# Pair- and group-interleaved DRAM layouts for the two scratch tensors, with the loads and stores that use them

A Trainium2 kernel in raw Bass, reviewed for correctness before it was run.

## The reference

~~~python
import numpy as np
import jax
import jax.numpy as jnp
def _softmax(x, axis=-1):
    return jax.nn.softmax(x, axis=axis)
def _gelu(x):
    return jax.nn.gelu(x, approximate=True)
def _silu(x):
    return jax.nn.silu(x)
def _sigmoid(x):
    return jax.nn.sigmoid(x)
def _layernorm(x, axis=-1, eps=1e-05):
    m = jnp.mean(x, axis=axis, keepdims=True)
    v = jnp.var(x, axis=axis, keepdims=True)
    return (x - m) / jnp.sqrt(v + eps)
def _scatter_add(tgt, idx, src, axis=0):
    return tgt.at[idx].add(src)
def _segment_sum(src, seg, n):
    return jax.ops.segment_sum(src, seg, n)
kernel_name = 'mk_adj_preln_d2_adj_r2_c015ac'
def setup_inputs(seed: int=0):
    np.random.seed(seed)
    _w = jnp.asarray
    def _rec_inputs():
        import jax
        import jax.numpy as jnp
        _gk = jax.random.key(seed)
        x = 7.22e-05 + 1 * jax.random.normal(jax.random.fold_in(_gk, 1), (64, 128, 512), jnp.float32)
        _w = (1.0 + jnp.arange(128, dtype=jnp.float32)) ** (-0.5)
        _w = _w / _w.mean()
        _pij = jnp.clip(0.015625 * _w[:, None] * _w[None, :], 0.0, 1.0)
        _a = jax.random.uniform(jax.random.fold_in(_gk, 2), (64, 128, 128)) < _pij
        _a = jnp.logical_or(_a, jnp.swapaxes(_a, -1, -2))
        _a = jnp.logical_or(_a, jnp.eye(128, dtype=bool))
        _af = _a.astype(jnp.float32)
        _af = _af * jax.random.uniform(jax.random.fold_in(_gk, 3), (64, 128, 128), jnp.float32, 0.05, 4.42607)
        adj = _af
        return (x, adj)
    x, adj = _rec_inputs()
    def _L0_gnn_setup():
        import jax, jax.numpy as jnp
        import numpy as np
        NUM_HEADS = 16
        key = jax.random.key(seed)
        ks = jax.random.split(key, 7)
        B, N, D = (16, 256, 512)
        return {'x': jax.random.normal(ks[0], (B, N, D), dtype=jnp.float32), 'spatial_encoding': jax.random.normal(ks[1], (B, N, N), dtype=jnp.float32), 'edge_encoding': jax.random.normal(ks[2], (B, N, N), dtype=jnp.float32), 'Wq': jax.random.normal(ks[3], (D, D), dtype=jnp.float32) * D ** (-0.5), 'Wk': jax.random.normal(ks[4], (D, D), dtype=jnp.float32) * D ** (-0.5), 'Wv': jax.random.normal(ks[5], (D, D), dtype=jnp.float32) * D ** (-0.5), 'Wo': jax.random.normal(ks[6], (D, D), dtype=jnp.float32) * D ** (-0.5)}
    _L0_gnn_all = _L0_gnn_setup()
    _L0_gnn_in = {k: v for k, v in _L0_gnn_all.items() if k in ('Wq', 'Wk', 'Wv', 'Wo')}
    del _L0_gnn_all
    def _L1_gnn_setup():
        import jax, jax.numpy as jnp
        import numpy as np
        B, N, H, E = (64, 256, 512, 4)
        BN_EPS = 1e-05
        key = jax.random.key(seed)
        ks = jax.random.split(key, 6)
        x = jax.random.normal(ks[0], (B, N, H), dtype=jnp.float32)
        adj = jax.random.uniform(ks[1], (B, N, N), dtype=jnp.float32)
        stdv = 1.0 / np.sqrt(H)
        expert_w = jax.random.uniform(ks[2], (E, H, H), minval=-stdv, maxval=stdv, dtype=jnp.float32)
        r_std = 1.0 / np.sqrt(H)
        router_w = jax.random.uniform(ks[3], (H, E), minval=-r_std, maxval=r_std, dtype=jnp.float32)
        router_b = jax.random.uniform(ks[4], (E,), minval=-r_std, maxval=r_std, dtype=jnp.float32)
        bn_gamma = jnp.ones((E, H), dtype=jnp.float32)
        bn_beta = jnp.zeros((E, H), dtype=jnp.float32)
        return {'x': x, 'adj': adj, 'router_w': router_w, 'router_b': router_b, 'expert_w': expert_w, 'bn_gamma': bn_gamma, 'bn_beta': bn_beta}
    _L1_gnn_all = _L1_gnn_setup()
    _L1_gnn_in = {k: v for k, v in _L1_gnn_all.items() if k in ('router_w', 'router_b', 'expert_w', 'bn_gamma', 'bn_beta')}
    del _L1_gnn_all
    return {'x': x, 'adj': adj, 'L0_gnn_Wq': _L0_gnn_in['Wq'], 'L0_gnn_Wk': _L0_gnn_in['Wk'], 'L0_gnn_Wv': _L0_gnn_in['Wv'], 'L0_gnn_Wo': _L0_gnn_in['Wo'], 'L1_gnn_router_w': _L1_gnn_in['router_w'], 'L1_gnn_router_b': _L1_gnn_in['router_b'], 'L1_gnn_expert_w': _L1_gnn_in['expert_w'], 'L1_gnn_bn_gamma': _L1_gnn_in['bn_gamma'], 'L1_gnn_bn_beta': _L1_gnn_in['bn_beta']}
def reference(x, adj, L0_gnn_Wq, L0_gnn_Wk, L0_gnn_Wv, L0_gnn_Wo, L1_gnn_router_w, L1_gnn_router_b, L1_gnn_expert_w, L1_gnn_bn_gamma, L1_gnn_bn_beta):
    import jax
    import jax.numpy as jnp
    def _L0_gnn_ref(x, spatial_encoding, edge_encoding, Wq, Wk, Wv, Wo):
        import jax, jax.numpy as jnp
        import numpy as np
        NUM_HEADS = 16
        B, N, D = x.shape
        H = NUM_HEADS
        hd = D // H
        scale = D ** (-0.5)
        def split_heads(t):
            return t.reshape(B, N, H, hd).transpose(0, 2, 1, 3)
        q = split_heads(x @ Wq.T)
        k = split_heads(x @ Wk.T)
        v = split_heads(x @ Wv.T)
        bias = (spatial_encoding + edge_encoding)[:, None]
        a = jnp.einsum('bhnd,bhmd->bhnm', q, k) * scale + bias
        row_nonzero = jnp.any(a != 0, axis=-1, keepdims=True)
        a = jnp.where(row_nonzero, a, -jnp.inf)
        p = jax.nn.softmax(a, axis=-1)
        p = jnp.where(jnp.isnan(p), 0.0, p)
        o = jnp.einsum('bhnm,bhmd->bhnd', p, v)
        o = o.transpose(0, 2, 1, 3).reshape(B, N, D)
        return o @ Wo.T
    def _L1_gnn_ref(x, adj, router_w, router_b, expert_w, bn_gamma, bn_beta):
        import jax, jax.numpy as jnp
        import numpy as np
        B, N, H, E = (64, 256, 512, 4)
        BN_EPS = 1e-05
        scores = x.mean(axis=1) @ router_w + router_b
        top1 = jnp.argmax(scores, axis=-1)
        n_exp = expert_w.shape[0]
        W = expert_w[top1]
        support = jnp.einsum('bnh,bhk->bnk', x, W)
        out = jnp.einsum('bnm,bmk->bnk', adj, support)
        s = jax.ops.segment_sum(out.sum(axis=1), top1, num_segments=n_exp)
        ss = jax.ops.segment_sum((out * out).sum(axis=1), top1, num_segments=n_exp)
        cnt = jax.ops.segment_sum(jnp.ones_like(top1, dtype=out.dtype), top1, num_segments=n_exp) * out.shape[1]
        cnt = jnp.maximum(cnt, 1.0)[:, None]
        mean = s / cnt
        var = ss / cnt - mean * mean
        m = mean[top1][:, None, :]
        inv = jax.lax.rsqrt(var[top1][:, None, :] + BN_EPS)
        y = (out - m) * inv * bn_gamma[top1][:, None, :] + bn_beta[top1][:, None, :]
        return jax.nn.relu(y)
    h = jnp.maximum(_layernorm(x, axis=-1), 0.0)
    x = x + _L0_gnn_ref(h, adj, adj, L0_gnn_Wq, L0_gnn_Wk, L0_gnn_Wv, L0_gnn_Wo)
    h = jnp.maximum(_layernorm(x, axis=-1), 0.0)
    x = x + _L1_gnn_ref(h, adj, L1_gnn_router_w, L1_gnn_router_b, L1_gnn_expert_w, L1_gnn_bn_gamma, L1_gnn_bn_beta)
    return x
_drawn_inputs = setup_inputs
def setup_inputs(seed=0):
    import zlib
    import numpy as np
    out = dict(_drawn_inputs(seed))
    spreads = {'L1_gnn_bn_gamma': (1.0, 0.2), 'L1_gnn_bn_beta': (0.0, 0.1)}
    factors = {'L0_gnn_Wq': 3.431, 'L0_gnn_Wk': 3.379}
    for name, (base, spread) in spreads.items():
        noise = np.random.default_rng([zlib.crc32(name.encode()), seed]).standard_normal(out[name].shape)
        drawn = base * np.exp(spread * noise) if base else spread * noise
        out[name] = jnp.asarray(drawn.astype(out[name].dtype))
    for name, factor in factors.items():
        out[name] = (out[name] * factor).astype(out[name].dtype)
    return out
~~~

## The kernel before

This version passed the check below.

Parts that the change does not touch are left out, as marked.

~~~python
from contextlib import ExitStack
import concourse.bass as bass
from concourse import mybir
F32 = mybir.dt.float32
F32R = mybir.dt.float32r
I32 = mybir.dt.int32
ALU = mybir.AluOpType
ACT = mybir.ActivationFunctionType
X = mybir.AxisListType.X
HEADS = 16
EPS = 1e-5
def wait(engine, semaphore, value):
    if not isinstance(value, int) or value > 0:
        engine.wait_ge(semaphore, value)
def exact_product(nc, out, a_hi, a_lo, b_hi, b_lo):
    terms = [t for k in range(len(a_hi)) for t in ((a_hi[k], b_hi[k]), (a_hi[k], b_lo[k]), (a_lo[k], b_hi[k]))]
    for n, (a, b) in enumerate(terms):
        last = nc.tensor.matmul(out, a, b, start=(n == 0), stop=(n == len(terms) - 1))
    return last
def keep_clock_up(nc, pe, out, ident, transposes):
    with pe.Fori(0, transposes // 4):
        for _ in range(4):
# ... lines 23 to 31 left out
def attention_layer(nc, ctx, sem, ident, x, adj, weights, x1_dram, expert_w, shared):
    w_hi, w_raw, w_raw_loaded, ew_hi_ready, ew_split, x1_in, x1_loaded = shared
    B, N, D = x.shape
    PAIRS = B // 2
    KC = D // 128
    R = 4
    C = HEADS // R
    HD = D // HEADS
    STEPS = 2 * C
    SCALE = float(D) ** -0.5
    STACKS = 16 * 3 * R
    PROBT_SLOTS = 8
    def sb(name, shape, dt=F32):
        return ctx.enter_context(nc.sbuf_tensor(name, shape, dt))
    def ps(name, shape):
        return ctx.enter_context(nc.psum_tensor(name, shape, F32))
    w_lo = sb("w_lo", [N, 4, KC, D], F32R)
    x_in, h = x1_in[:, 0:2], x1_in[:, 2:4]
    hT_hi = sb("hT_hi", [128, KC, 2, N], F32R)
    hT_lo = sb("hT_lo", [128, KC, 2, N], F32R)
    Q_LO, Q_HI, K_HI, K_LO = range(4)
# ... lines 53 to 59 left out
    o_lo = sb("o_lo", [128, C, N], F32R)
    x_res = sb("x_res", [N, 2, D])
    adj_in = sb("adj_in", [N, 2, N])
    adj2 = sb("adj2", [N, 2, N])
# ... lines 64 to 97 left out
    x1_ready = sem("x1_ready")
    x1_stored = [sem("x1_stored0"), sem("x1_stored1")]
    half_ready = sem("half_ready")
    PE_ORDER = """S0 T6' H1' O0'
# ... lines 102 to 108 left out
    ACT_ORDER = """H1' C6' E0
# ... lines 110 to 116 left out
    DVE_ORDER = """R7' L0 H1' B0
# ... lines 118 to 121 left out
                   R4 Q3 L5 B5
                   L6 R5 X1' B6
                   O0 R6 L7 H0 B7"""
    POOL_ORDER = "P7' D1' P0 P1 P2 P3 G P4 D0 P5 P6"
    SP_ORDER = "X K1' J Z1' Y0' Z0 K0 Y1'"
    AHEAD = {"sp": dict(X=2, J=1, K=1), "pe": dict(Q=1, V=1, H=2), "act": dict(Q=1, V=1, H=2, A=2),
             "dve": dict(Q=1, H=2, N=2, M=2), "pool": dict(G=2, D=1)}
    START = {("act", -2): "U0 A0 A1 H0", ("act", -1): "H1' U1 U2 Q0 Q1 U3 Q2 Q3 A0 A1 V0 H0",
             ("dve", -2): "N0 N1 M U0 H0", ("dve", -1): "H1' U1 U2 N0 N1 Q0 Q1 U3 M Q2 Q3 H0",
             ("sp", 0): "X K1' J Z1' Y0' Z0 W K0 Y1'",
             ("sp", PAIRS - 1): "K1' F Z1' Y0' Z0 Y1'",
             ("act", PAIRS): "C6' F0 C7' O1' F1", ("dve", PAIRS): "R7' F0 X0' O1' X1' F1"}
    Q_BANK, V_BANK, O_BANK, H_BANK = (2, 1, 0, 2), (2, 0), (1, 1), (1, 2)
    def tokens(engine, order, i):
        for t in (START.get((engine, i), order) if isinstance(i, int) else order).split():
            pair = 0 if t[0] in "UF" else i + (AHEAD[engine].get(t[0], 0) - t.endswith("'"))
            if not isinstance(pair, int) or 0 <= pair < PAIRS:
                yield t[0], int(t[1:].strip("'") or 0), pair
    def raw_weights(n):
        return (logits, prob, probT)[n % 3][:, 0:4].rearrange("p k r n -> p k (r n)")
    def exists(pair):
        return not isinstance(pair, int) or pair < PAIRS
    def run(engine, body):
        for i in (-2, -1, 0, 1):
            body(i)
        with engine.Fori(2, PAIRS - 2) as i:
            body(i)
        for i in (PAIRS - 2, PAIRS - 1, PAIRS):
            body(i)
    with nc.Block() as block:
        @block.sync
        def _(sp):
            sp.dma_start(x_in[:], x[0:2].rearrange("g n f -> n g f")).then_inc(x_loaded, 16)
            for n, w in enumerate(weights):
                if n >= 3:
                    sp.wait_ge(w_split, n - 2)
                sp.dma_start(raw_weights(n), w.rearrange("(k p) f -> p k f", p=128)).then_inc(w_loaded[n], 16)
            def body(i):
                for token, g, j in tokens("sp", SP_ORDER, i):
                    if token == "F":
                        for place in range(2):
                            sp.wait_ge(h_transposed, 2 * PAIRS)
                            sp.dma_start(x1_in[:, 2 * place:2 * place + 2], x1_dram[2 * place:2 * place + 2].rearrange("g n f -> n g f")).then_inc(x1_loaded[place], 16)
                    elif token == "W":
                        for e, loaded in enumerate(w_raw_loaded):
                            sp.dma_start(w_raw[:, e].bitcast(F32), expert_w[e].rearrange("(k p) f -> p k f", p=128)).then_inc(loaded, 16)
                    elif token == "X" and not (isinstance(j, int) and j == 0):
                        wait(sp, h_ready, 2 * j)
                        sp.dma_start(x_in[:], x[bass.ds(2 * j, 2)].rearrange("g n f -> n g f")).then_inc(x_loaded, 16)
                    elif token == "J":
                        wait(sp, adj_doubled, 2 * j)
                        sp.dma_start(adj_in[:], adj[bass.ds(2 * j, 2)].rearrange("g n m -> n g m")).then_inc(adj_loaded, 16)
                    elif token == "Z":
                        wait(sp, x1_stored[g], 16 * j)
                        sp.dma_start(x_res[:, g, :], x[bass.ds(2 * j + g, 1)].rearrange("g n f -> n (g f)")).then_inc(x_res_loaded[g], 16)
                    elif token == "Y":
                        wait(sp, x1_ready, 2 * j + g + 1)
                        sp.dma_start(x1_dram[bass.ds(2 * j + g, 1)].rearrange("g n f -> n (g f)"), x_res[:, g, :]).then_inc(x1_stored[g], 16)
                    elif token == "K":
                        wait(sp, qk_split, 4 * (j + 1))
                        wait(sp, scored, STEPS * (j - 1) + C * (g + 1))
                        for s, (a, b) in enumerate(((Q_HI, K_HI), (Q_LO, K_HI), (Q_HI, K_LO))):
                            for r in range(R):
                                sp.dma_start(
                                    stack[HD * s:HD * s + HD, g, r].bitcast(F32).rearrange("p t c n -> p t (c n)"),
                                    qk[HD * r:HD * r + HD, a:b + 1:b - a, g].bitcast(F32).rearrange("p t c n -> p t (c n)"),
                                ).then_inc(stacked[g], 16)
            run(sp, body)
            for g in range(2):
                sp.wait_ge(x1_stored[g], 16 * PAIRS)
        @block.gpsimd
        def _(pool):
            nc.gpsimd.memset(minus_half[:], -0.5).then_inc(half_ready, 1)
            pool.wait_ge(half_ready, 1)
            def body(i):
                for token, k, j in tokens("pool", POOL_ORDER, i):
                    if token == "P":
                        slot = k % 4
                        wait(pool, norm_ready, STEPS * j + k + 1)
                        nc.gpsimd.tensor_tensor(prob[:, slot], prob[:, slot],
                                                norm[:, slot].unsqueeze(2).to_broadcast([N, R, N]),
                                                ALU.mult).then_inc(normed, 1)
                    elif token == "G":
                        wait(pool, var_ready, j + 1)
                        wait(pool, h_ready, 2 * j)
                        nc.gpsimd.tensor_tensor(rstd[:], var_eps[:], minus_half[:], ALU.pow).then_inc(rstd_ready, 1)
                        wait(pool, rstd_ready, j + 1)
                        nc.gpsimd.tensor_tensor(shift[:], neg_mean[:], rstd[:], ALU.mult).then_inc(shift_ready, 1)
                    elif token == "D":
                        wait(pool, adj_loaded, 16 * (j + 1))
                        wait(pool, logits_ready, STEPS * (j - 1) + C * (k + 1))
                        nc.gpsimd.tensor_tensor(adj2[:, k], adj_in[:, k], adj_in[:, k], ALU.add).then_inc(adj_doubled, 1)
            run(pool, body)
        @block.scalar
        def _(act):
            def body(i):
                for token, k, j in tokens("act", ACT_ORDER, i):
                    slot = k % 4
                    if token == "U":
                        act.wait_ge(w_loaded[k], 16)
# ... lines 222 to 267 left out
        def _(dve):
            def body(i):
                for token, k, j in tokens("dve", DVE_ORDER, i):
# ... lines 271 to 306 left out
                    elif token == "X":
                        wait(dve, o_projected, 2 * j + k + 1)
                        wait(dve, x_res_loaded[k], 16 * (j + 1))
                        nc.vector.tensor_tensor(x_res[:, k], bank[:, O_BANK[k]], x_res[:, k],
                                                ALU.add).then_inc(x1_ready, 1)
                    elif token == "Q":
# ... lines 313 to 365 left out
                    elif token == "O":
                        wait(pe, o_split, 2 * j + k + 1)
                        if isinstance(j, int) and j == 0 and k == 0:
                            pe.wait_ge(w_split, 4)
                        if exists(j + 2):
                            wait(pe, *((hT_split, 2 * (j + 2) + 1), (qk_split, 4 * (j + 2) + 2))[k])
                        else:
                            wait(pe, x1_ready, 2 * j + k)
                        exact_product(nc, bank[:, O_BANK[k]], [o_hi[:, c] for c in range(C)], [o_lo[:, c] for c in range(C)],
                                      [w_hi[:, 3, c] for c in range(C)], [w_lo[:, 3, c] for c in range(C)]
                                      ).then_inc(o_projected, 1)
                    elif token == "Q":
                        if isinstance(j, int) and j == 0 and k % 2 == 0:
                            pe.wait_ge(w_split, k // 2 + 1)
                        wait(pe, *((hT_split, 2 * (j + 1)), (x1_ready, 2 * (j - 2) + 1), (v_copied, 2 * j),
                                   (qk_split, 4 * j + 1))[k])
                        for half in range(2):
                            m = 128 * (2 * (k % 2) + half)
                            last = exact_product(nc, bank[:, Q_BANK[k], 256 * half:256 * half + 256],
                                                 [w_hi[:, k // 2, kc, m:m + 128] for kc in range(KC)],
                                                 [w_lo[:, k // 2, kc, m:m + 128] for kc in range(KC)],
                                                 [hT_hi[:, kc] for kc in range(KC)], [hT_lo[:, kc] for kc in range(KC)])
                        last.then_inc(qk_projected, 1)
                    elif token == "V":
                        if isinstance(j, int) and j == 0 and k == 0:
                            pe.wait_ge(w_split, 3)
                        wait(pe, qk_split, 4 * j + (4, 3)[k])
                        exact_product(nc, bank[:, V_BANK[k]], [hT_hi[:, kc, k] for kc in range(KC)],
                                      [hT_lo[:, kc, k] for kc in range(KC)],
                                      [w_hi[:, 2, kc] for kc in range(KC)], [w_lo[:, 2, kc] for kc in range(KC)]
                                      ).then_inc(v_projected, 1)
                    elif token == "H":
                        wait(pe, h_ready, 2 * j + k + 1)
                        wait(pe, *((x1_ready, 2 * (j - 2)), (v_copied, 2 * (j - 1) + 1))[k])
                        for kc in range(KC):
                            last = nc.tensor.transpose(bank[:, H_BANK[k], 128 * kc:128 * kc + 128],
                                                       h[:, k, 128 * kc:128 * kc + 128], ident[:])
                        last.then_inc(h_transposed, 1)
            keep_clock_up(nc, pe, bank[:, 0, 0:128], ident, 40)
            run(pe, body)
def expert_layer(nc, ctx, sem, ident, x1_dram, adj_t, router_w, router_b, gamma, beta, out_dram, y, shared):
    ew_hi, w_raw, w_raw_loaded, ew_hi_ready, ew_split, x1_in, x1_loaded = shared
    B, N, D = x1_dram.shape
    E = w_raw.shape[1]
    KC = D // 128
    G = 4
    GROUPS = B // G
    STORED = 5
    STAYED = GROUPS - STORED
    assert STORED <= STAYED
    def sb(name, shape, dt=F32):
        return ctx.enter_context(nc.sbuf_tensor(name, shape, dt))
    def ps(name, shape):
        return ctx.enter_context(nc.psum_tensor(name, shape, F32))
    ew_lo = w_raw
    h2 = sb("h2", [N, G, D])
    outs = sb("outs", [N, STAYED, G, D])
    square = sb("square", [N, 2, D])
    adjT = sb("adjT", [N, G, N + 1])
    z_hi = sb("z_hi", [128, G, KC, N], F32R)
    z_lo = sb("z_lo", [128, G, KC, N], F32R)
    mean_h = sb("mean_h", [128, KC, G])
    sums = sb("sums", [N, 2, E, D])
    rw = sb("rw", [128, KC, E])
    rb = sb("rb", [2, E])
    expert_less_e = sb("expert_less_e", [2, E])
    score = sb("score", [2, E])
    score_max = sb("score_max", [2, 1])
    candidate = sb("candidate", [2, E])
    first = sb("first", [2, 1])
    top1 = sb("top1", [2, B // 2], I32)
    bn = sb("bn2", [N, G, 6])
    mean_sum = sb("mean_sum2", [N, G])
    mean_diff = sb("mean_diff2", [N, G])
    m2 = sb("m22", [N, G])
    var_eps = sb("var_eps2", [N, G])
    neg_mean = sb("neg_mean2", [N, G])
    minus_half = sb("minus_half2", [N, E * KC])
    rstd = sb("rstd2", [N, G])
    shift = sb("shift2", [N, G])
    ones = adjT[0:2, 3, 0:128]
    gamma_sb = sb("gamma_sb", [128, E, KC])
    beta_sb = sb("beta_sb", [128, E, KC])
    is_expert = adjT[0:2, 0, 0:E * B // 2].rearrange("p (e b) -> p e b", e=E)
    count = sb("count", [2, E])
    all_count = sb("all_count", [128, E])
    inv_count = sb("inv_count", [128, E])
    moment, coef = (adjT[:, place, 0:2 * E * KC].rearrange("p (t e c) -> p t e c", t=2, e=E) for place in (1, 2))
    mean_sq, var, inv_std = (adjT[:, 1, t * E * KC:(t + 1) * E * KC].rearrange("p (e c) -> p e c", e=E) for t in (2, 3, 4))
    assert KC == G
    x1_places = ([h2[:]] + [ew_hi[:, e].bitcast(F32) for e in range(E)] + [ew_lo[:, e].bitcast(F32) for e in range(E)]
                 + [z_hi[:].bitcast(F32).rearrange("p g c n -> p g (c n)"), x1_in[:]] + [z[:].bitcast(F32).rearrange("p g c n -> p g (c n)") for z in (z_lo,)])
    X1_PLACES = len(x1_places)
    affine = sums[:, 0].rearrange("p a (c n) -> p a c n", c=KC)
    adjT_ps = ps("adjT_ps", [N, G, N])
# ... lines 461 to 469 left out
    out_made, out_copied, squared, summed, square_summed = map(
        sem, ("out_made", "out_copied", "squared", "summed", "square_summed"))
    out_stored = [sem(f"out_stored{g}") for g in range(G)]
    counted, count_ready, inv_count_made, sums_transposed, moment_summed, moment_step = map(
        sem, ("counted", "count_ready", "inv_count_made", "sums_transposed", "moment_summed", "moment_step"))
    var_all_ready, inv_std_ready, coef_ready, rows_made = map(
        sem, ("var_all_ready", "inv_std_ready", "coef_ready", "rows_made"))
    t_made, act_applied, dve_applied, back_made, y_ready = map(
        sem, ("t_made", "act_applied", "dve_applied", "back_made", "y_ready"))
    x1_chunk_loaded = [sem(f"x1_chunk_loaded{q}") for q in range(GROUPS)]
    out_chunk_loaded = [sem(f"out_chunk_loaded{q}") for q in range(STORED)]
    y_stored = [sem(f"y_stored{q}") for q in range(GROUPS)]
    PE_ORDER = "E0 Z3' P0 M1 Z0 P1 E2 Z1 P2 M0 Z2 P3"
    ACT_ORDER = "P0 A2 Z0 P1 A3 Z1 P2 A0 Z2 P3 A1 Z3"
    DVE_ORDER = "M1 Y0 E0 Z0 S0 Y1 N0 Z1 S1 M0 Y2 Z2 S2 N1 Y3 Z3 S3"
    POOL_ORDER = "P0 P1 N0 P2 N1 P3"
    SP_ORDER = "P0 J0 P1 X1 J1 P2 J2 P3 X0 J3"
    AHEAD = {"sp": {"X0": 2, "X1": 1, "J": 1, "P": -1}, "pe": {"P": -1, "M1": -1, "E": -1},
             "act": {"A0": 1, "A1": 1, "P": -1}, "dve": {"N": 1, "S": -1, "E": -1, "M1": -1}, "pool": {"N": 1, "P": -1}}
    START = {("act", -1): "A0 A1 U2", ("act", 0): "A2 Z0 A3 Z1 U3 A0 Z2 A1 Z3",
# ... lines 490 to 494 left out
    def expert_of(group, g):
        return top1[g % 2:g % 2 + 1, bass.ds(2 * group + g // 2, 1)]
    def tokens(engine, order, i):
        ahead = AHEAD[engine]
        for t in (START.get((engine, i), order) if isinstance(i, int) else order).split():
            group = 0 if t[0] == "U" else i + (ahead.get(t, ahead.get(t[0], 0)) - t.endswith("'"))
            if not isinstance(group, int) or 0 <= group < GROUPS:
                yield t[0], int(t[1:].strip("'") or 0), group
    def run(engine, body):
        for i in (-2, -1, 0, 1, 2):
            body(i, False)
        with engine.Fori(3, STORED + 1) as i:
            body(i, False)
        body(STORED + 1, True)
        with engine.Fori(STORED + 2, GROUPS - 2) as i:
            body(i, True)
        for i in (GROUPS - 2, GROUPS - 1, GROUPS, GROUPS + 1):
            body(i, True)
    def out_of(group, g, stays):
        return outs[:, bass.ds(group - STORED if stays else group, 1), g].rearrange("p a f -> p (a f)")
    ORDER = [*range(STORED, GROUPS), *range(STORED)]
    LAST = ORDER.index(GROUPS - 1)
    def place_of(q):
        return outs[:, q if q < STAYED else q - STAYED]
    LAG = 2
    T_RING, D_RING, BACK_RING, AFFINE_RING = 3, 2, 3, 4
    ACT_CHUNKS = 3
    def t_ps(k):
        return z_ps[:, (k % T_RING) // 2, (k % T_RING) % 2]
    def d_ps(k):
        return (z_ps[:, 1, 1], router_ps[:])[k % D_RING][:, 0:N]
    def back_ps(k):
        return (out_ps[:, 0], out_ps[:, 1], adjT_ps[:].rearrange("p k n -> p (k n)"))[k % BACK_RING]
    ROW_BANKS = 6
    def row_ps(n):
        k = n % ROW_BANKS
        return out_ps[:, k] if k < 2 else z_ps[:, (k - 2) // 2, k % 2]
    with nc.Block() as block:
        @block.sync
        def _(sp):
            def body(i, stays):
                for token, g, group in tokens("sp", SP_ORDER, i):
                    if token == "X" and not (isinstance(group, int) and group == 0):
                        wait(sp, h2_ready, G * (group - 1) + 2 * g + 2)
                        sp.dma_start(x1_in[:, 2 * g:2 * g + 2], x1_dram[bass.ds(G * group + 2 * g, 2)].rearrange("g n f -> n g f")).then_inc(x1_loaded[g], 16)
                    elif token == "J":
                        wait(sp, z_made, G * (group - 1) + g + 1)
                        sp.dma_start(adjT[:, g, 0:N], adj_t[bass.ds(G * group + g, 1)].rearrange("g m n -> m (g n)")).then_inc(adjT_loaded[g], 16)
                        if isinstance(group, int) and group == 0 and g == 0:
                            for dst, src in ((rw[:], router_w), (rb[0:1], router_b), (rb[1:2], router_b), (gamma_sb[:], gamma), (beta_sb[:], beta)):
                                sp.dma_start(dst, src).then_inc(const_loaded, 16)
                    elif token == "P" and not stays:
                        wait(sp, out_copied, G * group + g + 1)
                        sp.dma_start(out_dram[bass.ds(G * group + g, 1)].rearrange("g n f -> n (g f)"), out_of(group, g, False)).then_inc(out_stored[g], 16)
            run(sp, body)
            def load_x1(q):
                if q != LAST:
                    sp.dma_start(x1_places[q % X1_PLACES], x1_dram[G * ORDER[q]:G * ORDER[q] + G].rearrange("g n f -> n g f")).then_inc(x1_chunk_loaded[q], 16)
            def load_out(q):
                sp.wait_ge(y_stored[q - STAYED], 16)
                sp.dma_start(place_of(q), out_dram[G * ORDER[q]:G * ORDER[q] + G].rearrange("g n f -> n g f")).then_inc(out_chunk_loaded[q - STAYED], 16)
            sp.wait_ge(z_made, B)
            load_x1(0)
            sp.wait_ge(out_made, B)
            for g in range(G):
                sp.wait_ge(out_stored[g], 16 * STORED)
            for q in range(1, STAYED):
                load_x1(q)
            for q in range(STAYED, GROUPS):
                load_out(q)
                if q >= X1_PLACES:
                    sp.wait_ge(y_ready, G * (q - X1_PLACES + 1))
                load_x1(q)
            for stored in y_stored:
                sp.wait_ge(stored, 16)
        @block.gpsimd
        def _(pool):
            nc.gpsimd.memset(minus_half[:], -0.5)
            for e in range(E):
                nc.gpsimd.memset(expert_less_e[:, e:e + 1], float(e - E))
            nc.gpsimd.memset(adjT[:, :, N:N + 1], 1.0 / N).then_inc(consts, 1)
            def body(i, stays):
                for token, g, group in tokens("pool", POOL_ORDER, i):
                    if token == "N":
                        if isinstance(group, int) and group == 0 and g == 0:
                            pool.wait_ge(consts, 1)
                        half = slice(2 * g, 2 * g + 2)
                        wait(pool, var_ready, 2 * group + g + 1)
                        wait(pool, h2_ready, G * (group - 1) + 2 * g + 2)
                        nc.gpsimd.tensor_tensor(rstd[:, half], var_eps[:, half], minus_half[:, half], ALU.pow).then_inc(rstd_ready, 1)
                        wait(pool, rstd_ready, 2 * group + g + 1)
                        nc.gpsimd.tensor_tensor(shift[:, half], neg_mean[:, half], rstd[:, half], ALU.mult).then_inc(shift_ready, 1)
                        if isinstance(group, int) and group == 0 and g == 1:
                            nc.gpsimd.memset(sums[:], 0.0).then_inc(consts, 1)
                            pool.wait_ge(consts, 2)
                    elif token == "P":
                        n = G * group + g
                        if g % 2 == 0:
                            wait(pool, routed, 2 * group + g // 2 + 1)
                        e, = loaded_expert(mybir.EngineType.Pool, expert_of(group, g))
                        wait(pool, out_copied, n + 1)
                        wait(pool, summed, n)
                        total = sums[:, 0, bass.ds(e, 1)].rearrange("p a f -> p (a f)")
                        nc.gpsimd.tensor_tensor(total, total, out_of(group, g, stays), ALU.add).then_inc(summed, 1)
            run(pool, body)
            pool.wait_ge(var_all_ready, 1)
# ... lines 601 to 603 left out
        def _(act):
            def body(i, stays):
                for token, g, group in tokens("act", ACT_ORDER, i):
# ... lines 607 to 610 left out
                    elif token == "A":
                        wait(act, shift_ready, 2 * group + g // 2 + 1)
                        wait(act, z_made, n - G + 1)
                        nc.scalar.activation(h2[:, g], x1_in[:, g], ACT.Relu, bias=shift[:, g:g + 1],
                                             scale=rstd[:, g:g + 1]).then_inc(h2_ready, 1)
                    elif token == "P":
                        wait(act, out_made, n + 1)
                        if stays:
                            act.wait_ge(out_stored[g], 16 * STORED)
                        wait(act, square_summed, n - 1)
                        nc.scalar.activation(out_of(group, g, stays), out_ps[:, g % 2], ACT.Copy).then_inc(out_copied, 1)
                        nc.scalar.activation(square[:, g % 2], out_ps[:, g % 2], ACT.Square).then_inc(squared, 1)
                    elif token == "Z":
# ... lines 624 to 630 left out
            def store_y(q):
                act.wait_ge(y_ready, G * (q + 1))
                act.dma_start(y[G * ORDER[q]:G * ORDER[q] + G].rearrange("g n f -> n g f"), place_of(q)).then_inc(y_stored[q], 16)
            for k in range(B):
                e, = loaded_expert(mybir.EngineType.Activation, expert_of(ORDER[k // G], k % G))
                act.wait_ge(t_made, k + 1)
                wait(act, back_made, k - AFFINE_RING + 1)
                for c in range(ACT_CHUNKS):
                    last = nc.scalar.activation(affine[:, k % AFFINE_RING, c], t_ps(k)[:, N * c:N * c + N], ACT.Relu,
                                                bias=coef[:, 1, bass.ds(e, 1), c], scale=coef[:, 0, bass.ds(e, 1), c])
                last.then_inc(act_applied, 1)
                if k % G == 2 and k > G:
# ... lines 643 to 645 left out
        def _(dve):
# ... lines 647 to 660 left out
            def body(i, stays):
                expert = {}
                for token, g, group in tokens("dve", DVE_ORDER, i):
# ... lines 664 to 668 left out
                    elif token == "N":
                        count_to = 2 * group + g + 1
                        half = slice(2 * g, 2 * g + 2)
                        of_half = [t[:, half] for t in (bn, mean_sum, mean_diff, m2)]
                        wait(dve, x1_loaded[g], 16 * (group + 1))
                        for place in range(2 * g, 2 * g + 2):
                            last = nc.vector.bn_stats(bn[:, place], x1_in[:, place])
                        last.then_inc(bn_done, 1)
                        wait(dve, bn_done, count_to)
# ... lines 678 to 684 left out
                    elif token == "E":
                        dve.wait_ge(routed, 2 * group + 2)
                        for row in range(2):
                            expert[row], expert[row + 2] = loaded_expert(mybir.EngineType.DVE, top1[row:row + 1, bass.ds(2 * group, 2)])
                    elif token == "S":
                        if isinstance(n, int) and n == B - G:
# ... lines 691 to 693 left out
                        wait(dve, square_summed, n)
                        total = sums[:, 1, bass.ds(e, 1)].rearrange("p a f -> p (a f)")
                        nc.vector.tensor_tensor(total, total, square[:, g % 2], ALU.add).then_inc(square_summed, 1)
                    elif token == "Y":
# ... lines 698 to 707 left out
                    elif token == "M":
# ... lines 709 to 721 left out
                        wait(dve, first_ready, r + 1)
                        nc.vector.tensor_scalar(top1[:, bass.ds(r, 1)], first[:], float(E), float(E - 1), ALU.add,
                                                ALU.min).then_inc(routed, 1)
            run(dve, body)
# ... lines 726 to 745 left out
            for k in range(B + LAG):
                if k < B:
                    e, = loaded_expert(mybir.EngineType.DVE, expert_of(ORDER[k // G], k % G))
                    dve.wait_ge(t_made, k + 1)
                    wait(dve, back_made, k - AFFINE_RING + 1)
                    for c in range(ACT_CHUNKS, KC):
                        nc.vector.tensor_scalar(affine[:, k % AFFINE_RING, c], d_ps(k), coef[:, 0, bass.ds(e, 1), c],
                                                coef[:, 1, bass.ds(e, 1), c], ALU.mult, ALU.add).then_inc(dve_applied, 1)
                if k >= LAG:
                    m = k - LAG
                    q, g = m // G, m % G
                    dve.wait_ge(back_made, m + 1)
                    if g == 0 and q != LAST:
                        dve.wait_ge(x1_chunk_loaded[q], 16)
                    nc.vector.scalar_tensor_tensor(out=place_of(q)[:, g], in0=back_ps(m), scalar=0.0,
                                                   in1=x1_places[q % X1_PLACES][:, g], op0=ALU.max,
                                                   op1=ALU.add).then_inc(y_ready, 1)
        @block.tensor
        def _(pe):
            def body(i, stays):
                expert = {}
                for token, g, group in tokens("pe", PE_ORDER, i):
# ... lines 768 to 792 left out
                    elif token == "P":
# ... lines 794 to 797 left out
                        wait(pe, squared, n - 1)
                        def of_expert(w, c):
                            return w[:, bass.ds(e, 1), c].rearrange("p a f -> p (a f)")
                        exact_product(nc, out_ps[:, g % 2], [z_hi[:, g, c] for c in range(KC)], [z_lo[:, g, c] for c in range(KC)],
                                      [of_expert(ew_hi, c) for c in range(KC)], [of_expert(ew_lo, c) for c in range(KC)]
                                      ).then_inc(out_made, 1)
            keep_clock_up(nc, pe, adjT_ps[:, 0], ident, 16)
            run(pe, body)
            pe.wait_ge(summed, B)
            pe.wait_ge(square_summed, B)
            pe.wait_ge(count_ready, 1)
            nc.tensor.matmul(router_ps[:, 0:E], ones, count[:], start=True, stop=True).then_inc(inv_count_made, 1)
            for n in range(2 * E):
                if n >= ROW_BANKS:
                    pe.wait_ge(moment_summed, n - ROW_BANKS + 1)
                for c in range(KC):
                    last = nc.tensor.transpose(row_ps(n)[:, 128 * c:128 * c + 128],
                                               sums[:, n // E, n % E, 128 * c:128 * c + 128], ident[:])
                last.then_inc(sums_transposed, 1)
            keep_clock_up(nc, pe, adjT_ps[:, 0], ident, 56)
            pe.wait_ge(moment_summed, 2 * E)
            for k in range(B + LAG):
                if k < B:
                    q, g = k // G, k % G
                    if q >= STAYED and g == 0:
                        pe.wait_ge(out_chunk_loaded[q - STAYED], 16)
                    wait(pe, act_applied, k - T_RING + 1)
                    wait(pe, dve_applied, k - D_RING + 1)
                    for c in range(KC):
                        to = t_ps(k)[:, N * c:N * c + N] if c < ACT_CHUNKS else d_ps(k)
                        last = nc.tensor.transpose(to, place_of(q)[:, g, N * c:N * c + N], ident[:])
                    last.then_inc(t_made, 1)
                if k >= LAG:
                    m = k - LAG
                    pe.wait_ge(act_applied, m + 1)
                    pe.wait_ge(dve_applied, m + 1)
                    wait(pe, y_ready, m - BACK_RING + 1)
                    for c in range(KC):
                        last = nc.tensor.transpose(back_ps(m)[:, N * c:N * c + N], affine[:, m % AFFINE_RING, c], ident[:])
                    last.then_inc(back_made, 1)
def program(nc, x, adj, adj_t, wq, wk, wv, wo, router_w, router_b, expert_w, gamma, beta, y):
    B, N, D = x.shape
    x1_dram = nc.dram_tensor("x1_dram", [B, N, D], F32, kind="Internal").ap()
    out_dram = nc.dram_tensor("out_dram", [B, N, D], F32, kind="Internal").ap()
    with ExitStack() as outer:
        def sem(name):
            return outer.enter_context(nc.semaphore(name))
        ident = outer.enter_context(nc.sbuf_tensor("ident", [128, 128], F32))
        ident_step = sem("ident_step")
        with nc.Block() as block:
            @block.gpsimd
            def _(pool):
                nc.gpsimd.memset(ident[:], 0.0).then_inc(ident_step, 1)
                pool.wait_ge(ident_step, 1)
                nc.gpsimd.affine_select(out=ident[:], in_=ident[:], compare_op=ALU.not_equal, fill=1.0, base=0,
                                        pattern=[[-1, 128]], channel_multiplier=1).then_inc(ident_step, 1)
                pool.wait_ge(ident_step, 2)
        E, D = expert_w.shape[0:2]
        w_hi = outer.enter_context(nc.sbuf_tensor("w_hi", [128, 4, D // 128, D], F32R))
        w_raw = outer.enter_context(nc.sbuf_tensor("expert_w_raw", [128, E, D // 128, D], F32R))
        x1_in = outer.enter_context(nc.sbuf_tensor("x1_in", [N, 4, D], F32))
        shared = (w_hi, w_raw, [sem(f"w_raw_loaded{e}") for e in range(E)], sem("ew_hi_ready"), sem("ew_split"),
                  x1_in, [sem("x1_loaded0"), sem("x1_loaded1")])
        with ExitStack() as ctx:
            attention_layer(nc, ctx, sem, ident, x, adj, (wq, wk, wv, wo), x1_dram, expert_w, shared)
        with ExitStack() as ctx:
            expert_layer(nc, ctx, sem, ident, x1_dram, adj_t, router_w, router_b, gamma, beta, out_dram, y, shared)
def kernel(x, adj, L0_gnn_Wq, L0_gnn_Wk, L0_gnn_Wv, L0_gnn_Wo, L1_gnn_router_w, L1_gnn_router_b, L1_gnn_expert_w,
           L1_gnn_bn_gamma, L1_gnn_bn_beta):
    import numpy as np
    import concourse.bacc as bacc
    from concourse.bass_utils import run_bass_kernel_spmd
    E, D = np.shape(L1_gnn_bn_gamma)
    C = D // 128
    def by_feature(a):
        return np.asarray(a).reshape(E, C, 128).transpose(2, 0, 1)
    inputs = {
        "x": x,
        "adj": adj,
        "adj_t": np.asarray(adj).transpose(0, 2, 1),
        "wq": np.asarray(L0_gnn_Wq).T,
        "wk": np.asarray(L0_gnn_Wk).T,
        "wv": np.asarray(L0_gnn_Wv).T,
        "wo": np.asarray(L0_gnn_Wo).T,
        "router_w": np.asarray(L1_gnn_router_w).reshape(C, 128, E).transpose(1, 0, 2),
        "router_b": np.asarray(L1_gnn_router_b).reshape(1, E),
# ... lines 884 to 887 left out
    arrays = {f"in_{name}": np.ascontiguousarray(a) for name, a in inputs.items()}
    nc = bacc.Bacc("TRN2", target_bir_lowering=False, num_devices=1)
    args = [nc.dram_tensor(name, a.shape, mybir.dt.from_np(a.dtype), kind="ExternalInput").ap() for name, a in arrays.items()]
    y = nc.dram_tensor("y", np.shape(x), F32, kind="ExternalOutput").ap()
# ... lines 892 to 894 left out
~~~

## The change

The change keeps the attention output and the spilled expert outputs in DRAM in the same partition-major order in which SBUF holds them. `x1_dram` becomes `[B // 2, N, 2, D]` and `out_dram` becomes `[B // 4, N, 4, D]`, so one node's rows for a pair or a group of graphs lie side by side. Loads of a pair or a group then read runs of 4 KiB or 8 KiB per partition instead of 2 KiB, while stores still write one 2 KiB row per partition. Semaphores, token orders and arithmetic stay as they were.

~~~diff
--- before.py
+++ after.py
@@ -160,9 +160,9 @@
                 for token, g, j in tokens("sp", SP_ORDER, i):
                     if token == "F":
                         for place in range(2):
                             sp.wait_ge(h_transposed, 2 * PAIRS)
-                            sp.dma_start(x1_in[:, 2 * place:2 * place + 2], x1_dram[2 * place:2 * place + 2].rearrange("g n f -> n g f")).then_inc(x1_loaded[place], 16)
+                            sp.dma_start(x1_in[:, 2 * place:2 * place + 2], x1_dram[place:place + 1].rearrange("p n g f -> n (p g) f")).then_inc(x1_loaded[place], 16)
                     elif token == "W":
                         for e, loaded in enumerate(w_raw_loaded):
                             sp.dma_start(w_raw[:, e].bitcast(F32), expert_w[e].rearrange("(k p) f -> p k f", p=128)).then_inc(loaded, 16)
                     elif token == "X" and not (isinstance(j, int) and j == 0):
@@ -175,9 +175,9 @@
                         wait(sp, x1_stored[g], 16 * j)
                         sp.dma_start(x_res[:, g, :], x[bass.ds(2 * j + g, 1)].rearrange("g n f -> n (g f)")).then_inc(x_res_loaded[g], 16)
                     elif token == "Y":
                         wait(sp, x1_ready, 2 * j + g + 1)
-                        sp.dma_start(x1_dram[bass.ds(2 * j + g, 1)].rearrange("g n f -> n (g f)"), x_res[:, g, :]).then_inc(x1_stored[g], 16)
+                        sp.dma_start(x1_dram[bass.ds(j, 1), :, g].rearrange("p n f -> n (p f)"), x_res[:, g, :]).then_inc(x1_stored[g], 16)
                     elif token == "K":
                         wait(sp, qk_split, 4 * (j + 1))
                         wait(sp, scored, STEPS * (j - 1) + C * (g + 1))
                         for s, (a, b) in enumerate(((Q_HI, K_HI), (Q_LO, K_HI), (Q_HI, K_LO))):
@@ -404,9 +404,9 @@
             keep_clock_up(nc, pe, bank[:, 0, 0:128], ident, 40)
             run(pe, body)
 def expert_layer(nc, ctx, sem, ident, x1_dram, adj_t, router_w, router_b, gamma, beta, out_dram, y, shared):
     ew_hi, w_raw, w_raw_loaded, ew_hi_ready, ew_split, x1_in, x1_loaded = shared
-    B, N, D = x1_dram.shape
+    B, N, D = y.shape
     E = w_raw.shape[1]
     KC = D // 128
     G = 4
     GROUPS = B // G
@@ -535,25 +535,25 @@
             def body(i, stays):
                 for token, g, group in tokens("sp", SP_ORDER, i):
                     if token == "X" and not (isinstance(group, int) and group == 0):
                         wait(sp, h2_ready, G * (group - 1) + 2 * g + 2)
-                        sp.dma_start(x1_in[:, 2 * g:2 * g + 2], x1_dram[bass.ds(G * group + 2 * g, 2)].rearrange("g n f -> n g f")).then_inc(x1_loaded[g], 16)
+                        sp.dma_start(x1_in[:, 2 * g:2 * g + 2], x1_dram[bass.ds(2 * group + g, 1)].rearrange("p n g f -> n (p g) f")).then_inc(x1_loaded[g], 16)
                     elif token == "J":
                         wait(sp, z_made, G * (group - 1) + g + 1)
                         sp.dma_start(adjT[:, g, 0:N], adj_t[bass.ds(G * group + g, 1)].rearrange("g m n -> m (g n)")).then_inc(adjT_loaded[g], 16)
                         if isinstance(group, int) and group == 0 and g == 0:
                             for dst, src in ((rw[:], router_w), (rb[0:1], router_b), (rb[1:2], router_b), (gamma_sb[:], gamma), (beta_sb[:], beta)):
                                 sp.dma_start(dst, src).then_inc(const_loaded, 16)
                     elif token == "P" and not stays:
                         wait(sp, out_copied, G * group + g + 1)
-                        sp.dma_start(out_dram[bass.ds(G * group + g, 1)].rearrange("g n f -> n (g f)"), out_of(group, g, False)).then_inc(out_stored[g], 16)
+                        sp.dma_start(out_dram[bass.ds(group, 1), :, g].rearrange("q n f -> n (q f)"), out_of(group, g, False)).then_inc(out_stored[g], 16)
             run(sp, body)
             def load_x1(q):
                 if q != LAST:
-                    sp.dma_start(x1_places[q % X1_PLACES], x1_dram[G * ORDER[q]:G * ORDER[q] + G].rearrange("g n f -> n g f")).then_inc(x1_chunk_loaded[q], 16)
+                    sp.dma_start(x1_places[q % X1_PLACES].rearrange("n (p g) f -> n p g f", p=2), x1_dram[2 * ORDER[q]:2 * ORDER[q] + 2].rearrange("p n g f -> n p g f")).then_inc(x1_chunk_loaded[q], 16)
             def load_out(q):
                 sp.wait_ge(y_stored[q - STAYED], 16)
-                sp.dma_start(place_of(q), out_dram[G * ORDER[q]:G * ORDER[q] + G].rearrange("g n f -> n g f")).then_inc(out_chunk_loaded[q - STAYED], 16)
+                sp.dma_start(place_of(q), out_dram[ORDER[q]]).then_inc(out_chunk_loaded[q - STAYED], 16)
             sp.wait_ge(z_made, B)
             load_x1(0)
             sp.wait_ge(out_made, B)
             for g in range(G):
@@ -836,10 +836,10 @@
                         last = nc.tensor.transpose(back_ps(m)[:, N * c:N * c + N], affine[:, m % AFFINE_RING, c], ident[:])
                     last.then_inc(back_made, 1)
 def program(nc, x, adj, adj_t, wq, wk, wv, wo, router_w, router_b, expert_w, gamma, beta, y):
     B, N, D = x.shape
-    x1_dram = nc.dram_tensor("x1_dram", [B, N, D], F32, kind="Internal").ap()
-    out_dram = nc.dram_tensor("out_dram", [B, N, D], F32, kind="Internal").ap()
+    x1_dram = nc.dram_tensor("x1_dram", [B // 2, N, 2, D], F32, kind="Internal").ap()
+    out_dram = nc.dram_tensor("out_dram", [B // 4, N, 4, D], F32, kind="Internal").ap()
     with ExitStack() as outer:
         def sem(name):
             return outer.enter_context(nc.semaphore(name))
         ident = outer.enter_context(nc.sbuf_tensor("ident", [128, 128], F32))
~~~

## The check

The check is the build for the chip, then a run in the instruction-level simulator with its race detector on. The run must end, and the outputs must be finite and agree with the reference within bounds. The ways it can end:

A. it passes
B. a data race: two accesses to the same memory (SBUF, PSUM or DRAM) that nothing orders, a PSUM bank conflict among them
C. a semaphore race: a wait that different increments can meet, or an increment or clear that is not ordered with a wait and can change what the wait sees
D. deadlock or hang: instructions wait on each other for ever, whether the build finds the cycle, the simulator stops, or the run times out
E. NaN or inf turns up in an output or on the way
F. wrong values: finite, but they differ from the reference by more than the check allows
G. a read of memory that was never written or still holds another tile's data, or an access out of bounds
H. the build refuses the kernel: no space, an operand or instruction that the hardware rules do not allow, or a check of the builder such as low-precision accumulation
I. the chip stops the program with an error

## The review, before the run

The change touches addresses only. No wait, increment or token order moves, so the main questions are whether every index names the same graph as before and whether the builder accepts the new access patterns.

**x1 mapping.** Y stores `x_res[:, g, :]`, which is graph 2j+g, to `x1_dram[bass.ds(j, 1), :, g]`. Pair j, slot g is that graph.
- F reads pairs 0 and 1 into `x1_in[:, 0:2]` and `x1_in[:, 2:4]`, which are graphs 0 to 3 as before.
- X reads pair `2 * group + g`, which is graphs 4·group+2g and the next, the old `G * group + 2 * g`. The largest group is 15, so the largest pair is 31, inside 32.
- `load_x1` reads pairs 2·ORDER[q] and the next. Its order (p, g) on both sides gives place 2p+g, the graph's number in the group.

**out mapping.** P stores to `out_dram[bass.ds(group, 1), :, g]` for groups 0 to 4. `load_out` reads `out_dram[ORDER[q]]` for q = 11..15, and ORDER there is 0..4. Both sides are [128, 4, 512]. Groups 5 to 15 of `out_dram` are never written and never read.

**Shape source.** `B, N, D = y.shape` gives 64, 128, 512. The old source `x1_dram.shape` would now have four entries. `attention_layer` takes its sizes from `x.shape`.

**Access patterns.** `"p n g f -> n (p g) f"` merges p of size 1, whose stride is unrelated to g. The old `"g n f -> n (g f)"` on a one-graph slice already relied on such a merge, for static and register offsets. `bass.ds` mixed with `:` and an integer already occurs in `out_of`.

The least trusted place is the four-dimensional pair in `load_x1`, `[128, 2, 2, 512]` on both sides.
- The source strides are 1024, 131072, 512 and 1. The last two dims merge into a run of 1024, leaving three dims.
- Every place is [128, 4, 512] and contiguous per partition: `h2`, four `ew_hi`, four `ew_lo`, `z_hi`, `x1_in`, `z_lo`. The destination therefore merges as well.
- A builder that counted dims before merging could refuse it. The K loads merge `(c n)` by hand, which keeps this doubt alive.
- Partitions stay in dim 0 of the SBUF side.

**DRAM ordering of x1.** F at sp trip 31 reads pairs 0 and 1. Earlier Z tokens on the same queue waited `x1_stored[g], 16 * j` with far larger j for both g. Later reads follow the closing `sp.wait_ge(x1_stored[g], 16 * PAIRS)`.

**Interleaved writes.** Stores of one pair are now interleaved in address: slot 0 covers elements n·1024 to +511 and slot 1 the next 512. For most pairs Z0 stands between Y0' and Y1' and waits for the first store. At trip PAIRS that Z0 is filtered out, so the two stores of pair 31 can overlap in time. The P stores of one group can do the same. No byte is shared, since each run is a full 2 KiB row. Only a detector that compared bounding ranges would object.

**DRAM ordering of out.** `load_out` comes after `sp.wait_ge(out_stored[g], 16 * STORED)` for all four g. Each of those semaphores receives five increments of 16 from groups 0 to 4, so 80 is exact.

**SBUF reuse.** `load_x1` for q ≥ 12 still waits `y_ready` at `G * (q - X1_PLACES + 1)`. `load_out` still waits `y_stored`. LAST is position 10, and `x1_places[10]` is `x1_in`, which still holds group 15 in graph order.

**Semaphores.** Each DMA keeps its single `then_inc` of 16 and every count is unchanged, so there is no new deadlock and no new ambiguous wait.

**Numerics and uninitialised reads.** All values are float32 copies. Every element of `x1_dram` is written by 64 stores of [128, 512].

**DMA limits.** The longest run is 8 KiB and each transfer has few descriptors. With 128 partitions outermost, all 16 engines take part.

Chances: A 89%, B 3%, C 1%, D 1%, E 0.5%, F 1.5%, G 1%, H 2.5%, I 0.5%.

Forecast: A.

## The result

The version passed the check. It also gave the right result on a Trainium2 chip.

## Which parts matter

Each of these was run through the same check:

- the change without its part at lines 164 to 164 (from `sp.dma_start(x1_in[:, 2 * place:2 * place + 2], x1_dram[2 * place:2 * `) of the kernel before: was refused by the build ("ValueError: Input dims and shape must have the same length. input_dims = [["g"], ["n"], ["f"]], input_shape = [2, 128, 2, 512] /   line 152, in attention_layer: @block.sync /   line 189, in _: run(sp, body)")
- the change without its part at lines 179 to 179 (from `sp.dma_start(x1_dram[bass.ds(2 * j + g, 1)].rearrange("g n f -> n (g f`) of the kernel before: was refused by the build ("ValueError: Input dims and shape must have the same length. input_dims = [["g"], ["n"], ["f"]], input_shape = [1, 128, 2, 512] /   line 152, in attention_layer: @block.sync /   line 189, in _: run(sp, body)")
- the change without its part at lines 552 to 841 (from `sp.dma_start(x1_places[q % X1_PLACES], x1_dram[G * ORDER[q]:G * ORDER[`) of the kernel before: was refused by the build ("ValueError: Input dims and shape must have the same length. input_dims = [["p"], ["n"], ["f"]], input_shape = [1, 128] /   line 152, in attention_layer: @block.sync /   line 189, in _: run(sp, body)")

## Why

The change moves addresses and nothing else. It holds if every store and every load name the same graph in the new layout, if the patterns build, and if the old waits still cover the new byte ranges.

**All sites change together.** `x1_dram` and `out_dram` gained a dimension. Three runs left one part out, and the build refused each with "Input dims and shape must have the same length".
- With the old F load, a three-name pattern met `[2, 128, 2, 512]`.
- With the old Y store, it met `[1, 128, 2, 512]`.
- With the part at lines 552 to 841 left out, the Y store's `x1_dram[bass.ds(j, 1), :, g]` met a three-dimensional tensor and gave `[1, 128]`.

So at these places a half-done change stops at build time and does not give wrong numbers. The X load, the P store and the `y.shape` line were not left out singly (not run).

**The index mapping.** The Y store puts graph 2j+g in pair j, slot g.
- F reads pairs 0 and 1, which are graphs 0 to 3.
- X reads pair `2 * group + g`; its largest value is 2·15+1 = 31, the last of 32.
- `load_x1` reads two pairs and splits the place with `"n (p g) f -> n p g f"`, so place 2p+g holds graph number 2p+g of the group.
- `load_out` reads `out_dram[ORDER[q]]`, and the P store wrote `out_dram[bass.ds(group, 1), :, g]`.

A slip of the right rank, such as F starting at `2 * place`, would read graphs 4 and 5 for place 1. The rank check would not see it, and wrong values would follow (not run).

**The patterns.** `"p n g f -> n (p g) f"` merges a dimension of size 1 with one whose stride is unrelated. `load_x1` uses four dimensions on both sides. The passing run shows that the builder takes both. It does not show whether the builder merged the last two dimensions.

**Sizes.** `B, N, D = y.shape` keeps 64, 128, 512 in the expert layer. Unpacking the four-dimensional `x1_dram.shape` into three names would fail in Python (not run).

**DRAM order for x1.** F runs on the SP queue in trip 31. In trip 30, Z1' (pair 29) waits for `x1_stored[1]` at 16·29 and Z0 (pair 30) for `x1_stored[0]` at 16·30. Pairs 0 and 1 had landed long before. All later reads follow `sp.wait_ge(x1_stored[g], 16 * PAIRS)`.

**DRAM order for out.** The P store runs only while `stays` is false, in trips up to 5, and its group is one behind the trip. Groups 0 to 4 are stored, so each `out_stored[g]` reaches 5·16 = 80. `load_out` comes after the wait for `16 * STORED`, which is 80. A STORED that did not match those trips would break this, but the change leaves it alone.

**Interleaved stores.** Two stores of one pair now alternate 2 KiB rows in DRAM and may be in flight together for pair 31. They share no byte, and the race detector reported nothing.

**Not settled.** No run shows whether the longer contiguous reads make the kernel faster.

## On a chip

The chip run gave the right result for these inputs; that does not by itself rule out a fault that depends on timing. That DRAM data has landed before each read back rests on the waits: the code waits for the full completion counts, and by the Trainium skill's "DMA: Bandwidth & Descriptors" a full count means that the data has landed. What the longer runs do to transfer time is not shown.

## The review in hindsight

The forecast of A was right. The deciding step was the mapping check: "Pair j, slot g is that graph", carried through F, X and `load_x1`, and the same for `out_dram` with groups 0 to 4 on both sides. The 80-count for `out_stored` closed the spill.

The place it trusted least, the four-dimensional pair in `load_x1`, built and ran. Its argument that both sides merge remains unshown, but the doubt about a refusal is closed.

One step was thin. For F it said that earlier Z tokens had waited "with far larger j" and gave no count. Trip 30 gives 16·29 and 16·30, which settles it. It also treated the shape changes as a list of sites to check, without noting that a missed site with a pattern of the old rank is refused at build, as the runs with a part left out show.

## What to carry to other kernels

When a scratch tensor's layout changes, list every store and load of it and write down which logical item each index names on both sides, with the largest index worked out. A rearrange left with the old number of names over a slice of the new rank fails at build, as two runs here show (in the third the new Y pattern met the old declaration), so the review should go mainly to slips that keep the rank. Check also every size unpacked from the tensor's shape, and that the waits on full DMA counts still cover all the stores behind each read.
